# A change to a kernel

A Trainium2 kernel in raw Bass. Each change is traced through the code before it is run; then its result is given, and at the end why.

## The inputs

From the reference program:

~~~python
kernel_name = 'mk_xattn_seq_d2_seqx_r8_e86f39'
~~~

The reference program's inputs, by name, type and shape:

~~~text
x: float32 [2, 512, 128]
ctx_1024: float32 [2, 77, 128]
L0_xattn_sa_ln_g: float32 [128]
L0_xattn_sa_ln_b: float32 [128]
L0_xattn_sa_in_w: float32 [384, 128]
L0_xattn_sa_in_b: float32 [384]
L0_xattn_sa_out_w: float32 [128, 128]
L0_xattn_sa_out_b: float32 [128]
L0_xattn_ca_q_ln_g: float32 [128]
L0_xattn_ca_q_ln_b: float32 [128]
L0_xattn_ca_kv_ln_g: float32 [128]
L0_xattn_ca_kv_ln_b: float32 [128]
L0_xattn_ca_in_w: float32 [384, 128]
L0_xattn_ca_in_b: float32 [384]
L0_xattn_ca_out_w: float32 [128, 128]
L0_xattn_ca_out_b: float32 [128]
L0_xattn_moe_ln_g: float32 [128]
L0_xattn_moe_ln_b: float32 [128]
L0_xattn_router_w: float32 [8, 128]
L0_xattn_router_b: float32 [8]
L0_xattn_e_fc1_w: float32 [8, 512, 128]
L0_xattn_e_fc1_b: float32 [8, 512]
L0_xattn_e_fc2_w: float32 [8, 128, 512]
L0_xattn_e_fc2_b: float32 [8, 128]
L1_xattn_sa_wq: float32 [128, 128]
L1_xattn_sa_bq: float32 [128]
L1_xattn_sa_wk: float32 [128, 128]
L1_xattn_sa_bk: float32 [128]
L1_xattn_sa_wv: float32 [128, 128]
L1_xattn_sa_bv: float32 [128]
L1_xattn_sa_wo: float32 [128, 128]
L1_xattn_sa_bo: float32 [128]
L1_xattn_ca_wq: float32 [128, 128]
L1_xattn_ca_bq: float32 [128]
L1_xattn_ca_wk: float32 [128, 128]
L1_xattn_ca_bk: float32 [128]
L1_xattn_ca_wv: float32 [128, 128]
L1_xattn_ca_bv: float32 [128]
L1_xattn_ca_wo: float32 [128, 128]
L1_xattn_ca_bo: float32 [128]
L1_xattn_ln1_g: float32 [128]
L1_xattn_ln1_b: float32 [128]
L1_xattn_ln2_g: float32 [128]
L1_xattn_ln2_b: float32 [128]
L1_xattn_ln3_g: float32 [128]
L1_xattn_ln3_b: float32 [128]
L1_xattn_router_w: float32 [128, 8]
L1_xattn_router_b: float32 [8]
L1_xattn_e_w1: float32 [8, 128, 512]
L1_xattn_e_b1: float32 [8, 512]
L1_xattn_e_w2: float32 [8, 512, 128]
L1_xattn_e_b2: float32 [8, 128]
~~~

## The kernel

This version passes the check below. Parts that the changes do not touch are left out, as marked.

~~~python
import concourse.bass as bass
from concourse import mybir
from contextlib import ExitStack
B, S, D, H, HD, E, F, SE = 2, 512, 128, 16, 8, 8, 512, 77
NT = S // 128
SP = SE + 1
GH = 4
NG = H // GH
NC = F // 128
EPS = 1e-5
BIG = 1e30
ATT = 2 * NG * 128 + 2 * 128
COL_BQ, COL_BK = 0, 16
COL_LN = 32
COL_B1 = 44
COL_B2 = COL_B1 + 2 * E * NC
COL_QLO, COL_KLO = COL_B2 + 2 * E, COL_B2 + 2 * E + 1
COL_BQL = COL_KLO + 1
COL_BKL = COL_BQL + 16
COL_RW = COL_BKL + 16
COL_RB = COL_RW + 2 * E
COL_DESC = COL_RB + 2 * E
NCOL = COL_DESC + E
LN_SA, LN_CAQ, LN_CTX, LN_MOE, LN_1, LN_2 = range(6)
ROW_BV, ROW_BO, ROW_LN = 0, 4, 8
NROW = 14
KRING, QRING, PRING = 3, 4, 6
HALF_MAGIC, NEWTON = 0x5F3759DF, 3
WSLOT = 3
def causal(n):
    return n in (4, 5)
def is_self(n):
    return n % 4 < 2
def att_of(n):
    return n // 2
MOE, LAST = 10, 20
def goal(n):
    return n + 2 if is_self(n) else MOE + 2 * (n // 4) + n % 2
def n_units(n):
    return 2 * NT if is_self(n) else 2
def n_max(n):
    return GH * NT if is_self(n) else NT
SEQUENCE = ([0, 1, 2, 3, 4, 8, 5, 9, 10, 6, 11, 7] + [(0, 0, 0), (0, 0, 1), (0, 0, 2), 12, 13, (0, 0, 3), (0, 0, 4),
# ... lines 44 to 47 left out
GSEQ = [g for g in SEQUENCE if isinstance(g, int)]
GPOS = {G: i for i, G in enumerate(GSEQ)}
SELFG = [G for G in GSEQ if is_self(G // NG)]
ITEMS = [g for g in SEQUENCE if not isinstance(g, int)]
ITEM = {it: i for i, it in enumerate(ITEMS)}
NSEQ = [0, 2, 1, 3, 4, 6, 5, 7]
def duration(g):
    if not isinstance(g, int):
        return 5.6
    return (9.5 if causal(g // NG) else 12.5) if is_self(g // NG) else 4.5
def consumer(step):
    return ("av", step[1], step[2] // 2) if step[0] == "unit" else ("fc2",) + step[1:4]
def wished_times():
# ... lines 61 to 64 left out
    want = {}
    ready = {0: 3.0, 1: 4.5}
# ... lines 67 to 69 left out
    for L in range(2):
# ... lines 71 to 82 left out
        for n in [4 * L + i for i in (0, 2, 1, 3)]:
# ... lines 84 to 86 left out
            for g in range(NG):
                G = NG * n + g
                t, d = start[G], duration(G)
                U, M = n_units(n), n_max(n)
# ... lines 91 to 111 left out
            for k, dt in (("aturn", 1.2), ("oproj", 1.5), ("norma", 1.0), ("normb", 1.2), ("normc", 1.2), ("turn", 1.5)):
                t += dt
                want[k, n if k in ("aturn", "oproj") else d] = t
            if d not in (MOE, MOE + 1):
                want["resid", d] = t + 0.1
            ready[d] = t
        for b in range(B):
            want["route", L, b] = ready[MOE + 2 * L + b] + 0.5
    want["watt", 2], want["watt", 3] = want["oproj", 1] + 0.1, want["oproj", 3] + 0.1
    for i, it in enumerate(ITEMS):
        t, d = start[it], duration(it)
        want[("fc1",) + it + (0,)], want[("fc1",) + it + (1,)] = t - 2.5, t - 1.2
        want[("cbc",) + it] = t
        want[("fc2",) + it] = t + 1.2
        if i < WSLOT:
            want[("wload",) + it], want[("wsplit",) + it] = 8.0 + i, 30.0 + 8 * i
        else:
            t0 = start[ITEMS[i - WSLOT]] + 1.3
            want[("wload",) + it], want[("wsplit",) + it] = t0, t0 + 4
        if it[2] == E - 1:
            want["mout", it[0], it[1]] = t + 4
            if it[0] == 1:
                for p, k in enumerate(("norma", "normb", "normc", "final")):
                    want[k, LAST + it[1]] = t + 5 + p
    return want
def required(s):
    k = s[0]
    G = s[1] if k in ("proj", "max", "mcols", "mt", "unit", "av", "oev", "otr") else None
    if G is not None:
        n, g = divmod(G, NG)
        p = GPOS[G]
        before = (lambda i: GSEQ[p - i]) if p else None
    if k == "proj":
        out = [("turn", n)]
        if n >= 4:
            out.append(("watt", att_of(n)))
        if s[2] == "q":
            out += [("proj", before(1), "q")] if p else []
            out += [("mt", before(QRING))] if p >= QRING else []
        else:
            i = SELFG.index(G)
            out += [("proj", SELFG[i - 1], "k")] if i else []
            out += [("unit", SELFG[i - KRING], 7)] if i >= KRING else []
        return out
    if k == "max":
        if s[2]:
            return [("max", G, s[2] - 1)]
        out = [("proj", G, "q"), ("proj", G, "k") if is_self(n) else ("cproj", n // 4, g)]
        out += [("max", before(1), n_max(before(1) // NG) - 1)] if p else []
        out += [("mcols", before(2))] if p >= 2 else []
        return out
    if k == "mcols":
        return [("max", G, n_max(n) - 1)] + ([("mt", before(1))] if p else [])
    if k == "mt":
        return [("mcols", G)] + ([("unit", before(2), n_units(before(2) // NG) - 1)] if p >= 2 else [])
    if k == "unit":
        if s[2]:
            return [("unit", G, s[2] - 1)]
        return [("mt", G)] + ([("unit", before(1), n_units(before(1) // NG) - 1)] if p else [])
    if k == "av":
        out = [("unit", G, 2 * s[2] + 1), ("vproj", n) if is_self(n) else ("cvproj", n // 4)]
        out += [("av", G, s[2] - 1)] if s[2] else [("oev", before(1))] if p else []
        return out
    if k == "oev":
        return [("av", G, n_units(n) // 2 - 1)] + ([("otr", before(2))] if p >= 2 else [])
    if k == "otr":
        return [("oev", G)] + ([("otr", before(1))] if p else []) + ([("aturn", n - 2)] if n >= 2 else [])
    if k == "aturn":
        i = NSEQ.index(s[1])
        return [("otr", NG * s[1] + g) for g in range(NG)] + ([("oproj", NSEQ[i - 1])] if i else [])
    if k == "oproj":
        return [("aturn", s[1]), ("resid", s[1])]
    if k == "norma":
        d = s[1]
        if d in (0, 1, "ctx"):
            return []
        return [("mout", 1, d - LAST) if d >= LAST else ("oproj", d - 2 if d < MOE else 4 * ((d - MOE) // 2) + 2 + d % 2)]
    if k in ("normb", "normc"):
        return [("norma" if k == "normb" else "normb", s[1])]
    if k == "turn":
        return [("mout", 0, s[1] - 4) if s[1] in (4, 5) else ("normc", s[1])]
    if k == "cturn":
        return [("normc", "ctx")] if s[1] == 0 else [("cvproj", 0)] + [("cproj", 0, g) for g in range(NG)]
    if k == "cproj":
        out = [("cturn", s[1])] + ([("cproj", s[1], s[2] - 1)] if s[2] else [])
        return out + ([("watt", 3)] + [("unit", G, 1) for G in range(8, 16)] if s[1] else [])
    if k == "cvproj":
        return [("cturn", s[1])] + ([("watt", 3)] + [("av", G, 0) for G in range(8, 16)] if s[1] else [])
    if k == "vproj":
        return [("turn", s[1])] + ([("watt", 2)] + [("av", 4 * (s[1] - 4) + 3, 3)] if s[1] >= 4 else [])
    if k == "resid":
        return [("turn", s[1])]
    if k == "watt":
        return [("oproj", 2 * (s[1] - 2)), ("oproj", 2 * (s[1] - 2) + 1)]
    if k == "route":
        return [("turn", MOE + 2 * s[1] + s[2])]
    if k in ("wload", "wsplit", "fc1", "cbc", "fc2"):
        it = s[1:4]
        i = ITEM[it]
        last = lambda j: [("fc2",) + ITEMS[i - j]] if i >= j else []
        if k == "wload":
            return last(WSLOT) + ([("wsplit",) + ITEMS[i - 1]] if i else [])
        if k == "wsplit":
            return [("wload",) + it]
        if k == "fc1":
            if s[4]:
                return [("fc1",) + it + (0,)]
            return [("wsplit",) + it, ("turn", MOE + 2 * it[0] + it[1])] + ([("fc1",) + ITEMS[i - 1] + (1,)] if i else [])
        if k == "cbc":
            return [("route",) + it[:2]] + last(2)
        return [("fc1",) + it + (1,), ("cbc",) + it] + last(1)
    if k == "mout":
        return [("fc2", s[1], s[2], E - 1)]
    if k == "final":
        return [("normc", s[1])]
    raise KeyError(s)
def make_plan():
    want = wished_times()
    left = sorted(want, key=lambda s: want[s])
    placed, plan, in_p = set(), [], []
    while left:
        for s in left:
            if not all(r in placed for r in required(s)):
                continue
            if s[0] in ("unit", "fc1"):
                if len(in_p) >= PRING and consumer(in_p[-PRING]) not in placed:
                    continue
                in_p.append(s)
            break
        else:
            raise ValueError(f"no step can follow; {left[:8]}")
        left.remove(s)
        placed.add(s)
        plan.append(s)
    return plan
PLAN = make_plan()
AT = {s: i for i, s in enumerate(PLAN)}
ORD, _seen = {}, {}
for _s in PLAN:
    ORD[_s] = _seen.get(_s[0], 0)
    _seen[_s[0]] = ORD[_s] + 1
def numbered(*kinds):
    return {s: i for i, s in enumerate(s for s in PLAN if s[0] in kinds)}
RING = numbered("proj", "cproj", "vproj", "cvproj", "mt", "otr", "aturn", "oproj", "turn", "cturn", "route", "mout",
                "max", "cbc", "fc2")
BANKS = 3
WIDE = numbered("unit", "fc1")
SPLIT = numbered("proj", "cproj")
KOUT = [s for s in SPLIT if s[0] == "cproj" or s[2] == "k"]
ADDS = {it: sum(1 for o in ITEMS[:i] if o[2]) for i, it in enumerate(ITEMS)}
def build(nc, x_in, ctx_in, watt_in, cols_in, rows_in, w_in, out):
    f32, f32r, i32 = mybir.dt.float32, mybir.dt.float32r, mybir.dt.int32
    ALU = mybir.AluOpType
    ACT = mybir.ActivationFunctionType
    AX = mybir.AxisListType
    ctx = ExitStack()
    with ctx:
        def sb(name, shape, dt=f32):
            return ctx.enter_context(nc.sbuf_tensor(name, shape, dt))
        def sem(name):
            return ctx.enter_context(nc.semaphore(name))
        ident = sb("ident", [128, 128])
        ident_r = sb("ident_r", [128, 128], f32r)
        mask = sb("mask", [128, 2, 128])
        mask_r = sb("mask_r", [128, 2, 128], f32r)
        cols = sb("cols", [128, NCOL])
        rows = sb("rows", [128, NROW, 128])
        watt = [sb(f"watt{i}", [128, ATT]) for i in range(2)]
        x = [sb(f"x{b}", [128, NT, 128]) for b in range(B)]
        res = [sb(f"res{b}", [128, NT, 128]) for b in range(B)]
        xhat = [sb(f"xhat{b}", [128, NT, 128]) for b in range(B)]
        hT = [sb(f"hT{b}", [128, S]) for b in range(B)]
        hT_hi = [sb(f"hT_hi{b}", [128, S], f32r) for b in range(B)]
        hT_lo = [sb(f"hT_lo{b}", [128, S], f32r) for b in range(B)]
        ctx_x = sb("ctx_x", [SE, B, 128])
        ctx_hat = sb("ctx_hat", [SE, B, 128])
        ctxT = sb("ctxT", [128, B, SP])
        stats = sb("stats", [128, 3, NT, 6])
        mv = sb("mv", [128, 3, NT, 2])
        rstd = sb("rstd", [128, 3, 3, NT])
        split_y = [sb(f"split_y{i}", [128, S]) for i in range(2)]
        split_hi = [sb(f"split_hi{i}", [128, S], f32r) for i in range(2)]
        k_out = [sb(f"k_out{i}", [128, S], f32r) for i in range(2)]
        q_st = [sb(f"q_st{i}", [128, S], f32r) for i in range(QRING)]
        q_max = [sb(f"q_max{i}", [128, S], f32r) for i in range(2)]
        k_m = [sb(f"k_m{i}", [128, GH, S], f32r) for i in range(KRING)]
        kc_m = sb("kc_m", [128, NG, GH, B * SP], f32r)
        v_aug = [sb(f"v_aug{i}", [128, NT, H, 32]) for i in range(2)]
        vc_aug = sb("vc_aug", [SE, B, H, 32])
        m_raw = [sb(f"m_raw{i}", [128, NT, GH]) for i in range(2)]
        m_cols = sb("m_cols", [128, NT, 128])
        P = [sb(f"P{i}", [128, 2, S]) for i in range(PRING)]
        o_sb = [sb(f"o_sb{i}", [128, S]) for i in range(2)]
        rden = [sb(f"rden{i}", [128, NT * GH]) for i in range(2)]
        a_tok = [sb(f"a_tok{b}", [128, NT, 128]) for b in range(B)]
        aT = sb("aT", [128, S])
# ... lines 308 to 317 left out
        ps = [ctx.enter_context(nc.psum_tensor(f"ps_ring{i}", [128, S], f32)) for i in range(BANKS)]
        ps_sc = [ctx.enter_context(nc.psum_tensor(f"ps_sc{i}", [128, 2, S], f32)) for i in range(2)]
        ps_o = ctx.enter_context(nc.psum_tensor("ps_o", [128, S], f32))
# ... lines 321 to 331 left out
        kc_moved = [sem(f"kc_moved{i}") for i in range(2)]
        mcols_ready = sem("mcols_ready")
        wide_written, wide_done, av_done = sem("wide_written"), sem("wide_done"), sem("av_done")
        o_ready = sem("o_ready")
# ... lines 336 to 340 left out
        dve_chain, pool_chain = sem("dve_chain"), sem("pool_chain")
        def col(i, p=128):
            return cols[0:p, i:i + 1]
        def row(i, p=128, n=NT):
            return rows[0:p, i, :].unsqueeze(1).to_broadcast([p, n, 128])
        def over_tiles(ap):
            return ap.unsqueeze(1).to_broadcast([128, NT, E])
        def over_experts(ap):
            return ap.unsqueeze(2).to_broadcast([128, NT, E])
        def bank_of(step):
            return ps[RING[step] % BANKS]
        def wait_written(eng, step):
            eng.wait_ge(written[RING[step] % BANKS], RING[step] // BANKS + 1)
        def wait_done(eng, step):
            eng.wait_ge(done[RING[step] % BANKS], RING[step] // BANKS + 1)
        def kslot(G):
            return SELFG.index(G) % KRING
        def kuse(G):
            return SELFG.index(G) // KRING + 1
        def kc_count(k):
            return sum(1 for i in range(k % 2, k + 1, 2) if KOUT[i][0] == "cproj")
        def wait_used(eng, step):
            c = consumer(step)
            if c[0] == "av":
                eng.wait_ge(av_done, ORD[c] + 1)
            else:
                wait_written(eng, c)
        def wait_units(eng, G):
            eng.wait_ge(wide_written, WIDE["unit", G, n_units(G // NG) - 1] + 1)
        WIDE_STEPS = list(WIDE)
        def q0_of(G, kb):
            return kb * 128 if causal(G // NG) else 0
        block = ctx.enter_context(nc.Block())
        @block.sync
        def _(sp):
            sp.dma_start(x[0][:, :, :], x_in[:, 0, :, :]).then_inc(x_loaded[0], 16)
            sp.dma_start(cols[:, :], cols_in).then_inc(consts_loaded, 16)
            sp.dma_start(watt[0][:, :], watt_in[0]).then_inc(watt_loaded[0], 16)
            sp.dma_start(x[1][:, :, :], x_in[:, 1, :, :]).then_inc(x_loaded[1], 16)
            sp.dma_start(ctx_x[:, :, :], ctx_in).then_inc(ctx_loaded, 16)
            sp.dma_start(rows[:, :, :], rows_in.unsqueeze(0).to_broadcast([128, NROW, 128])).then_inc(rows_loaded, 16)
            sp.dma_start(watt[1][:, :], watt_in[1]).then_inc(watt_loaded[1], 16)
            sp.wait_ge(pads_ready, 1)
            for s in PLAN:
                if s[0] == "watt":
                    a = s[1]
                    wait_written(sp, max(("oproj", 2 * (a - 2)), ("oproj", 2 * (a - 2) + 1), key=lambda o: AT[o]))
                    sp.dma_start(watt[a % 2][:, :], watt_in[a]).then_inc(watt_loaded[a % 2], 16)
                elif s[0] == "proj" and s[2] == "k":
                    G = s[1]
# ... lines 391 to 406 left out
                elif s[0] == "wload":
                    it = s[1:]
                    i = ITEM[it]
                    if i >= WSLOT:
                        wait_written(sp, ("fc2",) + ITEMS[i - WSLOT])
                        sp.wait_ge(w_split, 2 * (i - WSLOT + 1))
                    e = it[0] * E + it[2]
# ... lines 414 to 422 left out
        def _(pool):
            chain = [0]
            def link(ins):
                chain[0] += 1
                ins.then_inc(pool_chain, 1)
                pool.wait_ge(pool_chain, chain[0])
# ... lines 429 to 443 left out
            pool.tensor_tensor(rows[:, ROW_LN + 1, :], rows[:, ROW_LN + 1, :], rows[:, ROW_BO + 3, :],
                               ALU.add).then_inc(rows_ready, 1)
            pool.wait_ge(rows_ready, 1)
            for s in PLAN:
                if s in SPLIT:
# ... lines 449 to 451 left out
                    if s[0] == "proj" and s[2] == "q":
                        G = s[1]
                        q = GPOS[G]
                        if q >= QRING:
                            wait_done(pool, ("mt", GSEQ[q - QRING]))
                        dst = q_st[q % QRING]
                    else:
# ... lines 459 to 468 left out
                elif s[0] == "resid":
                    d = s[1]
                    b = d % 2
                    if d < 6:
                        if d < 2:
                            pool.wait_ge(x_loaded[b], 16)
                        else:
                            wait_done(pool, ("oproj", d - 2) if d < 4 else ("mout", 0, b))
                        pool.tensor_tensor(res[b][:, :, :], x[b][:, :, :], row(ROW_BO + d // 2),
                                           ALU.add).then_inc(res_ready, 1)
                    elif d in (6, 7, MOE + 2, MOE + 3):
                        r0 = ROW_LN + (0 if d < MOE else 2)
                        pool.wait_ge(xhat_ready, ORD["normc", d] + 1)
                        link(pool.tensor_tensor(res[b][:, :, :], xhat[b][:, :, :], row(r0), ALU.mult))
                        pool.tensor_tensor(res[b][:, :, :], res[b][:, :, :], row(r0 + 1),
                                           ALU.add).then_inc(res_ready, 1)
                elif s[0] == "turn" and s[1] >= MOE:
                    b = s[1] % 2
# ... lines 487 to 497 left out
                elif s[0] == "fc2" and s[3]:
                    b, i = s[2], ITEM[s[1:]]
                    wait_done(pool, s)
                    if ADDS[s[1:]]:
                        pool.wait_ge(acc_added, ADDS[s[1:]])
                    pool.tensor_tensor(acc[b][:, :], acc[b][:, :], eo[i % 2][:, :], ALU.add).then_inc(acc_added, 1)
        @block.scalar
        def _(act):
            exps = 0
            act.wait_ge(consts_loaded, 16)
            for s in PLAN:
# ... lines 509 to 543 left out
                elif s[0] == "unit":
# ... lines 545 to 550 left out
                    if t >= PRING:
                        wait_used(act, WIDE_STEPS[t - PRING])
                    act.activation(P[t % PRING][0:p, :, 0:w], ps_sc[t % 2][0:p, :, 0:w], ACT.Exp,
                                   scale=float(HD) ** -0.5).then_inc(wide_done, 1)
                elif s[0] == "oev":
                    G = s[1]
                    o = GPOS[G]
                    act.wait_ge(av_done, ORD["av", G, n_units(G // NG) // 2 - 1] + 1)
                    if o >= 2:
                        wait_written(act, ("otr", GSEQ[o - 2]))
                    act.activation(o_sb[o % 2][:, :], ps_o[:, :], ACT.Identity).then_inc(o_ready, 1)
                elif s[0] == "route":
# ... lines 563 to 567 left out
                elif s[0] == "fc1":
# ... lines 569 to 571 left out
                    if t >= PRING:
                        wait_used(act, WIDE_STEPS[t - PRING])
                    for c in range(2):
                        ins = act.activation(P[t % PRING][:, c, :], ps_sc[t % 2][:, c, :], ACT.Gelu,
                                             bias=col(COL_B1 + (L * E + e) * NC + 2 * half + c))
                    ins.then_inc(wide_done, 1)
                elif s[0] == "cbc":
                    i = ITEM[s[1:]]
                    if i >= 2:
                        wait_done(act, ("fc2",) + ITEMS[i - 2])
                    act.activation(gate_bc[i % 2][:, :], bank[:, :], ACT.Identity).then_inc(done[RING[s] % BANKS], 1)
        @block.tensor
        def _(pe):
            def turn_tiles(src, bank):
                for t in range(NT):
                    ins = pe.transpose(bank[:, t * 128:(t + 1) * 128], src[:, t, :], ident[:, :])
                return ins
            def wait_attention_weights(a):
                pe.wait_ge(watt_loaded[a % 2], 16 * (a // 2 + 1))
            pe.wait_ge(consts_loaded, 16)
            pe.wait_ge(ident_ready, 1)
            for s in PLAN:
# ... lines 594 to 597 left out
                if s[0] == "turn":
                    d = s[1]
                    b = d % 2
                    if d in (4, 5):
                        wait_done(pe, ("mout", 0, b))
                        turn_tiles(x[b], bank).then_inc(written[RING[s] % BANKS], 1)
                    else:
                        pe.wait_ge(xhat_ready, ORD["normc", d] + 1)
                        turn_tiles(xhat[b], bank).then_inc(written[RING[s] % BANKS], 1)
                elif s[0] == "cturn":
                    src = ctx_hat if s[1] == 0 else ctx_x
                    if s[1] == 0:
                        pe.wait_ge(xhat_ready, ORD["normc", "ctx"] + 1)
                    for b in range(B):
                        ins = pe.transpose(bank[:, b * SP:b * SP + SE], src[:, b, :], ident[0:SE, 0:SE])
                    ins.then_inc(written[RING[s] % BANKS], 1)
                elif s[0] == "proj":
                    G = s[1]
                    n, g = divmod(G, NG)
                    wait_attention_weights(att_of(n))
                    wait_done(pe, ("turn", n))
                    c = g * 128 + (0 if s[2] == "q" else NG * 128)
                    pe.matmul(bank[:, :], watt[att_of(n) % 2][:, c:c + 128], hT[n % 2][:, :],
                              start=True, stop=True).then_inc(written[RING[s] % BANKS], 1)
                elif s[0] == "cproj":
                    L, g = s[1], s[2]
                    wait_attention_weights(2 * L + 1)
                    wait_done(pe, ("cturn", L))
                    c = (NG + g) * 128
                    pe.matmul(bank[:, 0:B * SP], watt[1][:, c:c + 128], ctxT[:, :, :],
                              start=True, stop=True).then_inc(written[RING[s] % BANKS], 1)
                elif s[0] == "vproj":
                    n = s[1]
                    wait_done(pe, ("turn", n))
                    for t in range(NT):
                        ins = pe.matmul(bank[:, t * 128:(t + 1) * 128], hT[n % 2][:, t * 128:(t + 1) * 128],
                                        watt[att_of(n) % 2][:, 1024:1152], start=True, stop=True)
                    ins.then_inc(written[RING[s] % BANKS], 1)
                elif s[0] == "cvproj":
                    wait_done(pe, ("cturn", s[1]))
                    wait_attention_weights(2 * s[1] + 1)
                    for b in range(B):
# ... lines 640 to 642 left out
                elif s[0] == "max":
                    G, i = s[1], s[2]
                    n, g = divmod(G, NG)
                    if i == 0:
                        pe.wait_ge(stack_ready, SPLIT[("proj", G, "q")] + 1)
                        if is_self(n):
                            pe.wait_ge(k_moved[kslot(G)], 64 * kuse(G))
# ... lines 650 to 668 left out
                elif s[0] == "mt":
                    pe.wait_ge(mcols_ready, ORD["mcols", s[1]] + 1)
                    turn_tiles(m_cols, bank).then_inc(written[RING[s] % BANKS], 1)
                elif s[0] == "unit":
# ... lines 673 to 677 left out
                    if u == 0:
                        wait_done(pe, ("mt", G))
                    if t >= 2:
                        pe.wait_ge(wide_done, t - 1)
# ... lines 682 to 693 left out
                elif s[0] == "av":
# ... lines 695 to 698 left out
                    if kb == 0:
                        v = ("vproj", n) if is_self(n) else ("cvproj", n // 4)
                        wait_done(pe, v)
                        if GPOS[G]:
                            pe.wait_ge(o_ready, GPOS[G])
                    pair = [P[WIDE["unit", G, 2 * kb + i] % PRING] for i in range(2)]
                    pe.wait_ge(wide_done, WIDE["unit", G, 2 * kb + 1] + 1)
                    last = kb == n_units(n) // 2 - 1
                    for j in range(GH):
# ... lines 708 to 714 left out
                elif s[0] == "otr":
                    G = s[1]
                    pe.wait_ge(o_ready, GPOS[G] + 1)
                    for t in range(NT):
                        ins = pe.transpose(bank[:, t * 128:(t + 1) * 128], o_sb[GPOS[G] % 2][:, t * 128:(t + 1) * 128],
                                           ident[:, :])
                    ins.then_inc(written[RING[s] % BANKS], 1)
                elif s[0] == "aturn":
                    for G in range(NG * s[1], NG * (s[1] + 1)):
                        wait_done(pe, ("otr", G))
                    turn_tiles(a_tok[s[1] % 2], bank).then_inc(written[RING[s] % BANKS], 1)
                elif s[0] == "oproj":
                    n = s[1]
                    wait_done(pe, ("aturn", n))
                    for t in range(NT):
                        ins = pe.matmul(bank[:, t * 128:(t + 1) * 128], aT[:, t * 128:(t + 1) * 128],
                                        watt[att_of(n) % 2][:, 1152:1280], start=True, stop=True)
                    ins.then_inc(written[RING[s] % BANKS], 1)
                elif s[0] == "route":
                    L, b = s[1], s[2]
                    wait_done(pe, ("turn", MOE + 2 * L + b))
                    for t in range(NT):
                        ins = pe.matmul(bank[:, t * E:(t + 1) * E], hT[b][:, t * 128:(t + 1) * 128],
                                        cols[:, COL_RW + L * E:COL_RW + (L + 1) * E], start=True, stop=True)
                    ins.then_inc(written[RING[s] % BANKS], 1)
                elif s[0] == "fc1":
# ... lines 741 to 745 left out
                    if e == 0:
                        wait_done(pe, ("turn", MOE + 2 * L + b))
                        pe.wait_ge(hlo_ready, 2 * L + b + 1)
                    if t >= 2:
# ... lines 750 to 756 left out
                    ins.then_inc(wide_written, 1)
                elif s[0] == "cbc":
                    L, b, e = s[1:]
                    pe.wait_ge(comb_ready, ORD["route", L, b] + 1)
                    for t in range(NT):
                        ins = pe.transpose(bank[:, t * 128:(t + 1) * 128],
                                           comb[b][:, t, e:e + 1].to_broadcast([128, 128]), ident[:, :])
                    ins.then_inc(written[RING[s] % BANKS], 1)
                elif s[0] == "fc2":
                    k = ITEM[s[1:]]
                    i = k % WSLOT
                    pe.wait_ge(w_loaded[i], 32 * (k // WSLOT + 1))
                    for c in range(NC):
                        t = WIDE[("fc1",) + s[1:] + (c // 2,)]
                        pe.wait_ge(wide_done, t + 1)
                        ins = pe.matmul(bank[:, :], w2[i][:, c * 128:(c + 1) * 128], P[t % PRING][:, c % 2, :],
                                        start=c == 0, stop=c == NC - 1)
                    ins.then_inc(written[RING[s] % BANKS], 1)
                elif s[0] == "mout":
                    L, b = s[1], s[2]
                    pe.wait_ge(acc_added, ADDS[L, b, E - 1] + 1)
# ... lines 778 to 782 left out
        def _(dve):
            chain = [0]
            def link(ins):
                chain[0] += 1
                ins.then_inc(dve_chain, 1)
                dve.wait_ge(dve_chain, chain[0])
            def tiles(ap):
                return ap.rearrange("p (t d) -> p t d", d=128)
# ... lines 791 to 800 left out
            for s in PLAN:
                if s[0] in ("vproj", "cvproj", "mt", "otr", "oproj", "route", "mout", "max", "fc2"):
                    wait_written(dve, s)
                    bank = bank_of(s)
                if s[0] in ("norma", "normb", "normc"):
                    d = s[1]
                    i, p, src, dst = (2, SE, ctx_x, ctx_hat) if d == "ctx" else (d % 2, 128, x[d % 2], xhat[d % 2])
                    nt = src.shape[1]
                    v, y, sq = rstd[0:p, i, 0, 0:nt], rstd[0:p, i, 1, 0:nt], rstd[0:p, i, 2, 0:nt]
                if s[0] == "norma":
                    if d == "ctx":
                        dve.wait_ge(ctx_loaded, 16)
                    elif d < 2:
                        dve.wait_ge(x_loaded[d], 16)
                    for t in range(nt):
                        ins = dve.bn_stats(stats[0:p, i, t, :], src[:, t, :])
                    link(ins)
                    for t in range(nt):
                        ins = dve.bn_aggr(mv[0:p, i, t, :], stats[0:p, i, t, :])
                    link(ins)
                elif s[0] == "normb":
                    link(dve.tensor_scalar_add(v, mv[0:p, i, 0:nt, 1], EPS))
                    link(dve.tensor_single_scalar(sq.bitcast(i32), v.bitcast(i32), 1, ALU.logical_shift_right))
                    link(dve.tensor_scalar(y.bitcast(i32), sq.bitcast(i32), -1, HALF_MAGIC, ALU.mult, ALU.add))
                    for _ in range(NEWTON):
                        link(dve.scalar_tensor_tensor(sq, y, -0.5, y, ALU.mult, ALU.mult))
                        link(dve.tensor_tensor(sq, sq, v, ALU.mult))
                        link(dve.scalar_tensor_tensor(y, sq, 1.5, y, ALU.add, ALU.mult))
                elif s[0] == "normc":
                    for t in range(nt):
                        ins = dve.tensor_scalar(dst[:, t, :], src[:, t, :], mv[0:p, i, t, 0:1],
                                                rstd[0:p, i, 1, t:t + 1], ALU.subtract, ALU.mult)
                    ins.then_inc(xhat_ready, 1)
                elif s[0] == "vproj":
                    n = s[1]
                    dve.wait_ge(rows_ready, 1)
                    if n >= 4:
                        dve.wait_ge(av_done, ORD["av", 4 * (n - 4) + 3, 3] + 1)
                    dve.tensor_tensor(
                        v_aug[n % 2][:, :, :, 0:HD], bank[:, :].rearrange("p (t h d) -> p t h d", t=NT, h=H),
                        row(ROW_BV + att_of(n)).rearrange("p t (h d) -> p t h d", h=H), ALU.add).then_inc(done[RING[s] % BANKS], 1)
                elif s[0] == "cvproj":
                    L = s[1]
                    dve.wait_ge(rows_ready, 1)
                    if L == 1:
                        dve.wait_ge(av_done, max(ORD["av", G, 0] for G in range(8, 16)) + 1)
                    dve.tensor_tensor(
                        vc_aug[:, :, :, 0:HD],
                        bank[0:SE, 0:B * 128].rearrange("p (t h d) -> p t h d", t=B, h=H),
                        row(ROW_BV + 2 * L + 1, SE, B).rearrange("p t (h d) -> p t h d", h=H),
                        ALU.add).then_inc(done[RING[s] % BANKS], 1)
                elif s[0] == "max":
                    G, i = s[1], s[2]
                    n = G // NG
                    if is_self(n):
                        qb, j = divmod(i, GH)
                        w = (qb + 1) * 128 if causal(n) else S
                        dve.tensor_reduce(m_raw[GPOS[G] % 2][:, qb, j:j + 1], bank[:, 0:w], AX.X,
                                          ALU.max).then_inc(done[RING[s] % BANKS], 1)
                    else:
                        dve.tensor_reduce(m_raw[GPOS[G] % 2][:, i, :], tiles(bank[:, :])[:, :, 0:SE], AX.X,
                                          ALU.max).then_inc(done[RING[s] % BANKS], 1)
                elif s[0] == "mcols":
                    G = s[1]
                    dve.wait_ge(pads_ready, 1)
                    wait_done(dve, ("max", G, n_max(G // NG) - 1))
                    heads = m_cols[:, :, :].rearrange("p t (j c) -> p t j c", c=32)
                    hi, lo = heads[:, :, :, 24], heads[:, :, :, 25]
                    link(dve.tensor_scalar(hi.bitcast(f32r), m_raw[GPOS[G] % 2][:, :, :], -1.0, None, ALU.mult))
                    dve.scalar_tensor_tensor(lo, m_raw[GPOS[G] % 2][:, :, :], -1.0, hi, ALU.mult,
                                             ALU.subtract).then_inc(mcols_ready, 1)
                elif s[0] == "mt":
                    G = s[1]
                    dve.wait_ge(stack_ready, SPLIT[("proj", G, "q")] + 1)
                    if GPOS[G] >= 2:
                        wait_units(dve, GSEQ[GPOS[G] - 2])
                    dve.tensor_tensor(q_max[GPOS[G] % 2][:, :], bank[:, :], q_st[GPOS[G] % QRING][:, :].bitcast(f32),
                                      ALU.add).then_inc(done[RING[s] % BANKS], 1)
                    if not masks_made:
                        masks_made = True
                        dve.wait_ge(masks_ready, 1)
                        dve.tensor_copy(ident_r[:, :], ident[:, :])
                        dve.tensor_copy(mask_r[:, :, :], mask[:, :, :]).then_inc(masks_ready, 1)
                elif s[0] == "otr":
                    G = s[1]
                    b, g = G // NG % 2, G % NG
                    o = bank[:, :].rearrange("p (i c) -> p i c", c=32)
                    if GPOS[G] >= 2:
                        wait_done(dve, ("otr", GSEQ[GPOS[G] - 2]))
                    link(dve.reciprocal(rden[GPOS[G] % 2][:, :], o[:, :, HD]))
                    dve.tensor_tensor(a_tok[b][:, :, g * 32:(g + 1) * 32].rearrange("p t (j d) -> p t j d", d=HD),
                                      bank[:, :].rearrange("p (t j c) -> p t j c", j=GH, c=32)[:, :, :, 0:HD],
                                      rden[GPOS[G] % 2][:, :].rearrange("p (t j) -> p t j", j=GH).unsqueeze(3)
                                      .to_broadcast([128, NT, GH, HD]), ALU.mult).then_inc(done[RING[s] % BANKS], 1)
                elif s[0] == "oproj":
                    n = s[1]
                    b = n % 2
                    dve.wait_ge(res_ready, ORD[("resid", n)] + 1)
                    dve.tensor_tensor(x[b][:, :, :], tiles(bank[:, :]), res[b][:, :, :],
                                      ALU.add).then_inc(done[RING[s] % BANKS], 1)
                    wait_done(dve, s)
                elif s[0] == "route":
                    L, b = s[1], s[2]
                    def top(lg, m, one):
                        link(dve.tensor_reduce(rs[:, m, :], lg, AX.X, ALU.max))
                        link(dve.tensor_tensor(r[:, 3, :, :], lg, over_experts(rs[:, m, :]), ALU.is_equal))
                        link(dve.tensor_tensor(r[:, 3, :, :], r[:, 3, :, :],
                                               over_tiles(cols[:, COL_DESC:COL_DESC + E]), ALU.mult))
                        link(dve.tensor_reduce(rs[:, 0, :], r[:, 3, :, :], AX.X, ALU.max))
                        link(dve.tensor_tensor(one, r[:, 3, :, :], over_experts(rs[:, 0, :]), ALU.is_equal))
                    lg, one1, one2, rest = r[:, 0, :, :], r[:, 4, :, :], r[:, 5, :, :], r[:, 6, :, :]
                    dve.tensor_tensor(lg, bank[:, 0:NT * E].rearrange("p (t e) -> p t e", e=E),
                                      over_tiles(cols[:, COL_RB + L * E:COL_RB + (L + 1) * E]),
                                      ALU.add).then_inc(done[RING[s] % BANKS], 1)
                    wait_done(dve, s)
                    if L == 1:
                        link(dve.tensor_reduce(rs[:, 0, :], lg, AX.X, ALU.max))
                        dve.tensor_tensor(r[:, 1, :, :], lg, over_experts(rs[:, 0, :]),
                                          ALU.subtract).then_inc(exp_in, 1)
                        exps += 1
                        dve.wait_ge(exp_out, exps)
                        link(dve.tensor_reduce(rs[:, 1, :], r[:, 2, :, :], AX.X, ALU.add))
                        link(dve.reciprocal(rs[:, 2, :], rs[:, 1, :]))
                        link(dve.tensor_tensor(lg, r[:, 2, :, :], over_experts(rs[:, 2, :]), ALU.mult))
                    top(lg, 3, one1)
                    link(dve.scalar_tensor_tensor(rest, one1, -BIG, lg, ALU.mult, ALU.add))
                    top(rest, 4, one2)
                    dve.tensor_tensor(rs[:, 7, :], rs[:, 4, :], rs[:, 3, :], ALU.subtract).then_inc(exp_in, 1)
# ... lines 929 to 934 left out
                    link(dve.tensor_tensor(one2, one2, over_experts(rs[:, 5, :]), ALU.mult))
                    dve.tensor_tensor(comb[b][:, :, :], one1, one2, ALU.add).then_inc(comb_ready, 1)
                elif s[0] == "fc2":
                    L, b, e = s[1:]
                    i = ITEM[L, b, e]
                    wait_done(dve, ("cbc",) + s[1:])
                    if ADDS[s[1:]]:
                        dve.wait_ge(acc_added, ADDS[ITEMS[i - 1]])
                    dst = acc[b] if e == 0 else eo[i % 2]
                    dve.scalar_tensor_tensor(dst[:, :], bank[:, :], col(COL_B2 + L * E + e), gate_bc[i % 2][:, :],
                                             ALU.add, ALU.mult).then_inc(done[RING[s] % BANKS], 1)
                elif s[0] == "mout":
                    L, b = s[1], s[2]
                    if L == 1:
                        dve.wait_ge(res_ready, ORD[("resid", MOE + 2 + b)] + 1)
                    dve.tensor_tensor(x[b][:, :, :], tiles(bank[:, :]), (x if L == 0 else res)[b][:, :, :],
                                      ALU.add).then_inc(done[RING[s] % BANKS], 1)
                    wait_done(dve, s)
                elif s[0] == "final":
                    b = s[1] - LAST
                    dve.wait_ge(xhat_ready, ORD["normc", LAST + b] + 1)
                    link(dve.tensor_tensor(xhat[b][:, :, :], xhat[b][:, :, :], row(ROW_LN + 4), ALU.mult))
                    dve.tensor_tensor(res[b][:, :, :], xhat[b][:, :, :], row(ROW_LN + 5), ALU.add).then_inc(final_ready, 1)
ATTENTIONS = ("L0_xattn_sa", "L0_xattn_ca", "L1_xattn_sa", "L1_xattn_ca")
def attention_weights(inputs, np, a):
    t = ATTENTIONS[a]
    if a < 2:
        w, b = inputs[t + "_in_w"], inputs[t + "_in_b"]
        ws = [w[i * D:(i + 1) * D].T for i in range(3)] + [inputs[t + "_out_w"].T]
        bs = [b[i * D:(i + 1) * D] for i in range(3)] + [inputs[t + "_out_b"]]
    else:
        ws = [inputs[t + "_w" + c] for c in "qkvo"]
        bs = [inputs[t + "_b" + c] for c in "qkvo"]
    return ws, bs
def stack_heads(w, np):
    w = w.reshape(-1, NG, GH, 1, HD)
    return np.concatenate([w, w, w, np.zeros_like(w)], axis=3).reshape(-1, NG, GH * 32)
def kernel(**inputs):
    import numpy as np
# ... lines 974 to 979 left out
    watt = np.zeros((4, 128, ATT), f)
# ... lines 981 to 1019 left out
    args = [nc.dram_tensor(name, a.shape, mybir.dt.float32, kind="ExternalInput").ap() for name, a in arrays.items()]
    args.append(nc.dram_tensor("out_0", (128, B, NT, D), mybir.dt.float32, kind="ExternalOutput").ap())
# ... lines 1022 to 1025 left out
~~~

## The check

Each version is built for the chip and then run in the instruction-level simulator with its race detector on. The run must end, and the outputs must be finite and agree with the reference within bounds. A version can fail by a data race, a semaphore race, a deadlock, NaN or inf, wrong values, a read of memory that it has not written, or a refusal by the build. The simulator fills memory that was never written with NaN and refuses most reads of bytes that still belong to an earlier tile.

## Change 1, to the kernel above

~~~diff
--- before.py
+++ after.py
@@ -225,24 +225,119 @@
     if k == "final":
         return [("normc", s[1])]
     raise KeyError(s)
-def make_plan():
+READS = {("turn", "proj"), ("watt", "proj"), ("proj", "max"), ("cproj", "max"), ("max", "mcols"), ("mcols", "mt"),
+         ("mt", "unit"), ("unit", "av"), ("vproj", "av"), ("cvproj", "av"), ("oev", "av"), ("av", "oev"), ("oev", "otr"),
+         ("otr", "aturn"), ("aturn", "oproj"), ("resid", "oproj"), ("mout", "norma"), ("oproj", "norma"),
+         ("norma", "normb"), ("normb", "normc"), ("normc", "turn"), ("mout", "turn"), ("normc", "cturn"),
+         ("cturn", "cproj"), ("cturn", "cvproj"), ("watt", "cproj"), ("watt", "vproj"), ("watt", "cvproj"),
+         ("turn", "vproj"), ("turn", "resid"), ("turn", "route"), ("wload", "wsplit"), ("wsplit", "fc1"),
+         ("turn", "fc1"), ("route", "cbc"), ("fc1", "fc2"), ("cbc", "fc2"), ("fc2", "mout"), ("normc", "final")}
+RING_KINDS = ("proj", "cproj", "vproj", "cvproj", "mt", "otr", "aturn", "oproj", "turn", "cturn", "route", "mout",
+              "max", "cbc", "fc2")
+BANKS = 3
+HOP = 0.12
+START = {"PE": 8.0, "ACT": 9.0, "DVE": 6.0, "POOL": 12.0, "DMA": 6.0}
+def stages(s):
+    k = s[0]
+    n = s[1] // NG if k in ("proj", "max", "mcols", "mt", "unit", "av", "oev", "otr") else None
+    if k == "proj":
+        return [("PE", .86), ("ACT", 1.2), ("POOL", 1.3)] + ([("DMA", 2.4), ("LAG", 2.0)] if s[2] == "k" else [])
+    if k == "max":
+        if not is_self(n):
+            return [("PE", .17), ("DVE", .40)]
+        w = (s[2] // GH + 1) / NT if causal(n) else 1
+        return [("PE", .22 * w + (.07 if causal(n) else 0)), ("DVE", .08 + .53 * w)]
+    if k == "unit":
+        if not is_self(n):
+            return [("PE", .46), ("ACT", .92)]
+        w = 1 - s[2] // 2 / NT if causal(n) else 1
+        return [("PE", .43 * w + (.13 if causal(n) else 0)), ("ACT", .08 + .84 * w)]
+    if k == "av":
+        w = 1 - s[2] / NT if causal(n) else 1
+        return [("PE", .84 * w)]
+    if k == "fc1":
+        return [("PE", 1.28), ("ACT", 1.16)]
+    return {"mcols": [("DVE", .35)], "mt": [("PE", .45), ("DVE", .66)], "oev": [("ACT", .5)],
+            "otr": [("PE", .45), ("DVE", .5)], "aturn": [("PE", .45), ("ACT", .5)], "oproj": [("PE", .45), ("DVE", .7)],
+            "norma": [("DVE", 1.3)], "normb": [("DVE", 1.3)], "normc": [("DVE", 1.1)],
+            "turn": [("PE", .45), ("ACT", 1.1 if s[1] in (4, 5) or s[1] != "ctx" and s[1] >= MOE else .6)]
+            + ([("POOL", 1.25)] if s[1] != "ctx" and s[1] >= MOE else []),
+            "cturn": [("PE", .3), ("ACT", .3)], "cproj": [("PE", .3), ("ACT", .6), ("POOL", .5), ("DMA", 2.4), ("LAG", 2)],
+            "vproj": [("PE", .86), ("DVE", .7)], "cvproj": [("PE", .3), ("DVE", .4)],
+            "resid": [("POOL", 1.3 if s[1] in (0, 1, 2, 3, 4, 5) else 2.6)], "watt": [("DMA", .6), ("LAG", 3.0)],
+            "route": [("PE", .3), ("DVE", 1.8 if s[1] == 0 else 2.6), ("ACT", .1), ("DVE", .7)],
+            "cbc": [("PE", .45), ("ACT", .5)], "fc2": [("PE", 3.42), ("DVE", .7)] + ([("POOL", 1.3)] if s[-1] else []),
+            "wload": [("DMA", 1.2), ("LAG", 3.0)], "wsplit": [("POOL", 3.1)], "mout": [("PE", .45), ("DVE", .7)],
+            "final": [("DVE", 2.0)]}[k]
+RATE, SWITCH = 0.05, 1.0
+def make_plan(rate=RATE, switch=SWITCH, seq=None):
     want = wished_times()
-    left = sorted(want, key=lambda s: want[s])
-    placed, plan, in_p = set(), [], []
-    while left:
-        for s in left:
-            if not all(r in placed for r in required(s)):
+    needs = {s: required(s) for s in want}
+    waiting = {s: sum(1 for r in needs[s]) for s in want}
+    after = {s: [] for s in want}
+    for s in want:
+        for r in needs[s]:
+            after[r].append(s)
+    free = dict(START)
+    ring, wide, function = [], [], None
+    first, end = {}, {}
+    plan = []
+    ready = {s: max([0.0]) for s in want if not waiting[s]}
+    fixed = {}
+    while len(plan) < len(want):
+        best = None
+        for s, t in ready.items():
+            eng = stages(s)[0][0] if s not in fixed else fixed[s]
+            fixed[s] = eng
+            start = max(t, free[eng])
+            cost = 0
+            if s[0] in RING_KINDS and len(ring) >= BANKS:
+                start = max(start, end[ring[-BANKS]] + HOP)
+            if s[0] in ("unit", "fc1"):
+                if len(wide) % 2 and consumer(s) != consumer(wide[-1]):
+                    continue
+                if len(wide) >= PRING and consumer(wide[-PRING]) not in first:
+                    continue
+                if len(wide) >= 2:
+                    start = max(start, end[wide[-2]] + HOP)
+                if function not in (None, s[0]):
+                    cost = switch
+            key = start + rate * want[s] + cost
+            if best is None or key < best[0]:
+                best = (key, s, start)
+        if best is None:
+            raise ValueError(f"no step can follow {plan[-5:]}: {list(ready)}")
+        _, s, t = best
+        del ready[s]
+        plan.append(s)
+        if s[0] in RING_KINDS:
+            ring.append(s)
+        result = 0
+        for i, (eng, d) in enumerate(stages(s)):
+            if eng == "LAG":
+                t += d
                 continue
-            if s[0] in ("unit", "fc1"):
-                if len(in_p) >= PRING and consumer(in_p[-PRING]) not in placed:
-                    continue
-                in_p.append(s)
-            break
-        else:
-            raise ValueError(f"no step can follow; {left[:8]}")
-        left.remove(s)
-        placed.add(s)
-        plan.append(s)
+            t = max(t, free[eng])
+            if s[0] in ("unit", "fc1") and eng == "ACT":
+                if len(wide) >= PRING:
+                    t = max(t, first[consumer(wide[-PRING])])
+                if function != s[0]:
+                    d += 1.3
+                function = s[0]
+            t += d
+            free[eng] = t
+            t += HOP
+            if i == 0:
+                first[s] = t
+        if s[0] in ("unit", "fc1"):
+            wide.append(s)
+        end[s] = t
+        for o in after[s]:
+            waiting[o] -= 1
+            if not waiting[o]:
+                ready[o] = max([end[r] if (r[0], o[0]) in READS else first[r] - HOP for r in needs[o]])
+    make_plan.length = max(end.values())
+    make_plan.first, make_plan.end = first, end
     return plan
 PLAN = make_plan()
 AT = {s: i for i, s in enumerate(PLAN)}
@@ -252,9 +347,7 @@
     _seen[_s[0]] = ORD[_s] + 1
 def numbered(*kinds):
     return {s: i for i, s in enumerate(s for s in PLAN if s[0] in kinds)}
-RING = numbered("proj", "cproj", "vproj", "cvproj", "mt", "otr", "aturn", "oproj", "turn", "cturn", "route", "mout",
-                "max", "cbc", "fc2")
-BANKS = 3
+RING = numbered(*RING_KINDS)
 WIDE = numbered("unit", "fc1")
 SPLIT = numbered("proj", "cproj")
 KOUT = [s for s in SPLIT if s[0] == "cproj" or s[2] == "k"]
@@ -855,9 +948,13 @@
                     if is_self(n):
                         qb, j = divmod(i, GH)
                         w = (qb + 1) * 128 if causal(n) else S
+                        if i == 0 and GPOS[G] >= 2:
+                            dve.wait_ge(mcols_ready, GPOS[G] - 1)
                         dve.tensor_reduce(m_raw[GPOS[G] % 2][:, qb, j:j + 1], bank[:, 0:w], AX.X,
                                           ALU.max).then_inc(done[RING[s] % BANKS], 1)
                     else:
+                        if i == 0 and GPOS[G] >= 2:
+                            dve.wait_ge(mcols_ready, GPOS[G] - 1)
                         dve.tensor_reduce(m_raw[GPOS[G] % 2][:, i, :], tiles(bank[:, :])[:, :, 0:SE], AX.X,
                                           ALU.max).then_inc(done[RING[s] % BANKS], 1)
                 elif s[0] == "mcols":
~~~

### Trace

1. The diff in order.
 - `make_plan` is rewritten. It becomes a greedy scheduler over a time model (`stages`, `HOP`, `START`, `READS`), keyed by start time plus 0.05 times the wished time plus a switch cost. It alters the global `PLAN`, hence `AT`, `ORD`, `RING`, `WIDE`, `SPLIT`, `KOUT`, the PSUM bank of each ring step and the P slot of each wide step.
 - `RING_KINDS` and `BANKS` move above the scheduler with the same 15 kinds and the value 3.
 - In the DVE `max` branch, both forms gain `dve.wait_ge(mcols_ready, GPOS[G] - 1)` at `i == 0`, for `GPOS[G] >= 2`. This concerns `m_raw`.
 - No buffer, shape or operand is new.

2. Does the new planner run? `waiting[s]` counts every entry of `required(s)`, and `after[r]` receives one entry per requirement, so duplicates balance. A requirement absent from `want` would raise KeyError, but the old loop needed each one in `placed`, so it would also have failed. The dict at the end of `stages` evaluates all its entries for each step. For `("norma", "ctx")` the test is `s[1] != "ctx" and s[1] >= MOE`, which short-circuits. `s[-1]` and `s[1]` exist for every step, and `s[2]` is used only for proj, max, unit and av. No first stage is LAG, so `free[eng]` has its key. The function completes unless no step can follow.

3. Can the pair rule strand the planner? With `len(wide)` odd, only a step with the same consumer may follow. Wide step 0 is `unit(G,0)` with consumer `("av",G,0)`; step 1 must be `unit(G,1)`, which needs only `unit(G,0)`. For fc1, half 1 needs only half 0. At `len(wide)=6`, `wide[-6]` is step 0; at 7 it is step 1, with the same consumer, so the second of a pair is never blocked once the first passed. An `av` needs its units, its V projection and the previous `oev`, none of which depends on a later wide step. An `fc2` needs `cbc`, which needs `route` and an older `fc2`. No stall shows.

4. Can any engine wait on a later step? Every engine walks the one `PLAN`. The bank wait names ring step minus 3, which is earlier. `wait_used` for t names the consumer of t-6, and the planner demands `consumer(wide[-PRING])` in `first`. PE's `wide_done >= t-1` needs wide step t-2. The new wait at GPOS 2 is `mcols_ready >= 1`, at GPOS 31 `>= 30`; `required` puts `("mcols", before(2))` before the first max, and DVE itself issued it earlier. The printed waits point backwards.

5. Is the new count right? `mcols` follows `mt(before(1))`, which follows the previous `mcols`, so the k-th increment belongs to GPOS k-1. For GPOS p the slot `p % 2` was last read by `mcols` of p-2, whose second instruction makes the count p-1. That instruction reads `m_raw` last and carries the increment. The Trainium skill's VectorE page warns that the drain does not make same-engine read-after-write safe; here the reuse is guarded explicitly for the opposite hazard. Only DVE increments this semaphore, and the threshold fits one increment.

6. Are other DVE reuses now exposed? `rden[p%2]` waits on `otr` p-2. `q_max[p%2]` waits on the units of p-2. `m_cols` of p is rewritten after DVE's `mt` p-1 waited on PE's transposes of it. `normb` and `normc` of other batches may now interleave, but `i` is 0, 1 or 2 by tensor, and each batch's next `norma` follows its `oproj` or `mout`, after which DVE executes `wait_done(dve, s)`. `eo[i%2]` waits for `ADDS[ITEMS[i-1]]` adds, covering item i-2; fc2 order follows `last(1)`. These close.

7. Do cross-engine reuses follow the new order? `a_tok[b]` for n needs `aturn(n-2)` earlier in the plan; DVE's `wait_written` on `otr` then covers PE's earlier reads, since the TensorE page says matmuls finish in program order. `aT` is serialized by `NSEQ`. `ps_o` is rewritten after `o_ready >= GPOS`. `v_aug[n%2]` at n=4 waits for `av(3,3)`, at n=5 for `av(7,3)`, with ordinals from the new `ORD`. `q_st` reuse waits on `mt` four groups back, later than the PE max reads. `res[b]` for d=2..5 waits on `oproj` or `mout`; for 6, 7, 12 and 13 it waits on `normc`.

8. Does `watt` stay safe? SP waits for the later `oproj` by `AT`, recomputed. All earlier readers of that slot precede it on PE. However, PE's `vproj` has no `wait_attention_weights`: could the new plan place it before a `proj` of the same weights? For n=0, `proj(0,"q")` and `vproj(0)` both become ready at the end of `turn(0)`, with the same PE and ring start. The key then differs only by 0.05 times `want`, the old sort key. For n=4, both need `turn(4)` and `watt` 2; `proj(16,"q")` also needs the preceding q projection and an old `mt`, expected to be done before the first layer's `mout`. The order then again follows `want`. The exact values lie in the left-out part of `wished_times`, so this is the residual risk.

9. Do counting semaphores survive reordering? Written counts on a bank come only from PE, and a bank is rewritten only after its previous done, so one increment meets each threshold. `wload` follows `wsplit` of the previous item, so `w_split` counts by item. `kc_count(k)` is computed from `KOUT`, itself rebuilt from the plan, and `kuse` follows `SELFG`, an order `required` fixes. The move waits themselves are left out of the kernel listing, except PE's wait on `k_moved`.

10. Can values change? The accumulation within each fc2, av and add chain keeps its order (`ADDS`, `ITEMS`, kb). Bank assignments change, yet each group completes within one step. `ps_sc` alternates by t as before, and `fc2` still reads its own two P slots by `WIDE`.

11. Forecast: the change is a reordering under the same `required` relation, with indices and thresholds rederived from the plan. The riskiest new access is the early max write into `m_raw[GPOS[G] % 2]` while `mcols` two groups back may be reading; `dve.wait_ge(mcols_ready, GPOS[G] - 1)` closes it. The unguarded `vproj` read of `watt` is the strongest remaining doubt, followed by left-out waits. A pass is expected; a data race would be the likeliest failure.

Verdict before the run: it passes the check (chance of passing: 80 in 100).

### Result

The version passed the check.

## Why change 1 passed

A near version failed with a data race:

~~~text
RaceCondition: Single-core race (core 0)
WRITE(m_raw1) without proper synchronization with prior op READ(m_raw1) which is DVE instruction #243, but this WRITE is only synchronized with DVE instructions through #242.
Prior Instruction I-6567 : DVE TensorScalarPtr wait:S[dve_chain]>=71 out=[dt.float32@m_cols_set+25:[[512, 128], [32, 16]]] in=[dt.float32@m_raw1_set:[[16, 128], [1, 16]], -1, dt.float32@m_cols_set+24:[[512, 128], [32, 16]]] op0=AluOpType.mult reverse0=False op1=AluOpType.subtract reverse1=False apply_transpose=False is_tensor_scalar_addr=False is_scalar_tensor_tensor=True is_tensor_tensor_scan=False negate_second_output=False  update:S[mcols_ready]++1
[cut]
~~~

From that version to this one:

~~~diff
--- before.py
+++ after.py
@@ -295,4 +295,6 @@
                 start = max(start, end[ring[-BANKS]] + HOP)
             if s[0] in ("unit", "fc1"):
+                if len(wide) % 2 and consumer(s) != consumer(wide[-1]):
+                    continue
                 if len(wide) >= PRING and consumer(wide[-PRING]) not in first:
                     continue
@@ -947,7 +949,11 @@
                         qb, j = divmod(i, GH)
                         w = (qb + 1) * 128 if causal(n) else S
+                        if i == 0 and GPOS[G] >= 2:
+                            dve.wait_ge(mcols_ready, GPOS[G] - 1)
                         dve.tensor_reduce(m_raw[GPOS[G] % 2][:, qb, j:j + 1], bank[:, 0:w], AX.X,
                                           ALU.max).then_inc(done[RING[s] % BANKS], 1)
                     else:
+                        if i == 0 and GPOS[G] >= 2:
+                            dve.wait_ge(mcols_ready, GPOS[G] - 1)
                         dve.tensor_reduce(m_raw[GPOS[G] % 2][:, i, :], tiles(bank[:, :])[:, :, 0:SE], AX.X,
                                           ALU.max).then_inc(done[RING[s] % BANKS], 1)
~~~

The place most easily broken is `m_raw[GPOS[G] % 2]`. The second `mcols` instruction, the `scalar_tensor_tensor` into `lo`, reads that slot and increments only `mcols_ready`. When the group two places later starts its `max` steps, DVE writes the same slot. Being on one queue is not the ordering the checker accepts: the message says the write to `m_raw1` was synchronized with DVE instructions "through #242", while the read is #243.

The line that keeps it right is `dve.wait_ge(mcols_ready, GPOS[G] - 1)` at `i == 0`. For position p, the read to be covered is that of position p-2, whose increment brings the count to p-1.

The near version lacks both copies of this wait, and its blamed read carries `update:S[mcols_ready]++1`, the very semaphore the wait names. Its other differing hunk, the pair rule for wide steps, can change the plan but adds no wait for `m_raw`.

In the original kernel the wait is also absent. Likely the old plan let a later DVE wait on other engines' work, such as that of `mt`, cover the read before the slot was rewritten; the plan itself is not printed. The rule comes from the message: a DVE write after a DVE read of the same slot needs a synchronization that reaches that read.

On a chip. No chip run of this version is shown, and a pass in the simulator leaves that open.

The trace in hindsight. The forecast was right. Step 5 decided it, with the correct count p-1 and the correct last reader. Step 2 says the dict in `stages` is evaluated "for each step"; proj, max, unit, av and fc1 return before it, which does not alter the step's conclusion. Step 8 says the key "differs only by 0.05 times `want`"; for `proj(0,"q")` and `vproj(0)` that holds, since neither has a switch cost and free engine and ring bounds are shared. Step 4 says "The printed waits point backwards", though it tested only some of them; the pass bears this out for this plan. Step 7's claim that the `q_st` wait comes "later than the PE max reads" follows from `mt` needing `mcols`, which needs the last max. Step 8 rested on the left-out part of `wished_times`, and step 9 left the move waits open. The pass settles the doubt about `vproj` reading `watt` for this plan in the simulator; it does not settle it for every plan.

To carry over. When a new schedule lets steps move closer together, check each double-buffered slot written and read on one engine for a semaphore wait that reaches the slot's last reader, and recount its threshold.
